# A change to a kernel

A Trainium2 kernel in Tile. Each change is traced through the code before it is run; then its result is given, and at the end why.

## The inputs

The reference program's inputs, by name, type and shape:

~~~text
x: float32 [16, 192, 32, 32]
L0_conv_ln_w: float32 [192]
L0_conv_ln_b: float32 [192]
L0_conv_w_up: float32 [192, 768]
L0_conv_b_up: float32 [768]
L0_conv_conv_k: float32 [384, 4]
L0_conv_conv_b: float32 [384]
L0_conv_w_q: float32 [384, 384]
L0_conv_w_k: float32 [384, 384]
L0_conv_w_i: float32 [1152, 12]
L0_conv_b_i: float32 [12]
L0_conv_w_f: float32 [1152, 12]
L0_conv_b_f: float32 [12]
L0_conv_skip: float32 [384]
L0_conv_mh_w: float32 [384]
L0_conv_mh_b: float32 [384]
L0_conv_w_down: float32 [384, 192]
L0_conv_b_down: float32 [192]
L0_conv_w_lin: float32 [192, 192]
L0_conv_b_lin: float32 [192]
L0_conv_conv2_w: float32 [192, 192, 3, 3]
L0_conv_conv2_b: float32 [192]
L0_conv_bn_g: float32 [192]
L0_conv_bn_b: float32 [192]
L1_conv_norm_w: float32 [192]
L1_conv_norm_b: float32 [192]
L1_conv_skip_scale: float32 [1]
L1_conv_in_proj_w: float32 [768, 192]
L1_conv_conv_w: float32 [384, 4]
L1_conv_conv_b: float32 [384]
L1_conv_x_proj_w: float32 [44, 384]
L1_conv_dt_proj_w: float32 [384, 12]
L1_conv_dt_proj_b: float32 [384]
L1_conv_A_log: float32 [384, 16]
L1_conv_D: float32 [384]
L1_conv_out_proj_w: float32 [192, 384]
L1_conv_proj_w: float32 [192, 192]
L1_conv_proj_b: float32 [192]
L2_conv_w: float32 [192, 1, 3, 3]
L2_conv_b: float32 [192]
L2_conv_gamma: float32 [192]
L2_conv_beta: float32 [192]
L3_conv_W_in: float32 [192, 768]
L3_conv_b_in: float32 [768]
L3_conv_conv_w: float32 [384, 1, 4, 4]
L3_conv_conv_b: float32 [384]
L3_conv_x_proj_w: float32 [4, 44, 384]
L3_conv_dt_proj_w: float32 [4, 384, 12]
L3_conv_dt_proj_b: float32 [4, 384]
L3_conv_A_log: float32 [4, 384, 16]
L3_conv_Ds: float32 [4, 384]
L3_conv_ln_g: float32 [384]
L3_conv_ln_b: float32 [384]
L3_conv_W_out: float32 [384, 192]
L3_conv_b_out: float32 [192]
L3_conv_dw_w: float32 [192, 1, 3, 3]
L3_conv_dw_b: float32 [192]
L3_conv_bn_g: float32 [192]
L3_conv_bn_b: float32 [192]
L3_conv_bn_mean: float32 [192]
L3_conv_bn_var: float32 [192]
L3_conv_pw_w: float32 [192, 192]
L3_conv_pw_b: float32 [192]
L3_conv_r_w: float32 [2, 192]
L3_conv_r_b: float32 [2]
~~~

## The kernel

This version passes the check below. Parts that the changes do not touch are left out, as marked.

~~~python
import math
import numpy as np
import concourse.bacc as bacc
import concourse.bass as bass
import concourse.tile as tile
from concourse import mybir
from concourse.bass_utils import run_bass_kernel_spmd
F32 = mybir.dt.float32
AF = mybir.ActivationFunctionType
ALU = mybir.AluOpType
AX = mybir.AxisListType
PSUM = bass.MemoryType.PSUM
DRAM = bass.MemoryType.DRAM
ADD, SUB, MUL, MAX, MIN, POW = ALU.add, ALU.subtract, ALU.mult, ALU.max, ALU.min, ALU.pow
C = 192
HP = 96
DI = 384
S = 1024
W = 32
NH, DH = 12, 32
NS, RK = 16, 12
XD = RK + 2 * NS
U = 512
# ... lines 24 to 26 left out
class Pack:
    def __init__(self, parts):
        self.parts, self.cols, self.at = parts, [], {}
    def add(self, name, a):
        a = np.asarray(a, np.float32)
        self.at[name] = (sum(c.shape[1] for c in self.cols), a.shape[1])
        self.cols.append(a)
# ... lines 34 to 75 left out
def lay_out(a):
# ... lines 77 to 147 left out
    arrays = {k: np.ascontiguousarray(v) for k, v in arrays.items()}
    return arrays, p96.at, p128.at, const.at, const0.at
# ... lines 150 to 176 stand in the diff
class Chunk:
    def __init__(self, unit, c, g):
        self.unit, self.c, self.g = unit, c, g
        self.tok = slice(c * 128, c * 128 + 128)
class Unit:
    def __init__(self, b, half, colmajor, rev, carry_in, carry_out):
        self.b, self.half, self.colmajor, self.rev = b, half, colmajor, rev
        self.carry_in, self.carry_out = carry_in, carry_out
        self.c, self.diag, self.ready = {}, {}, False
class Program:
    def __init__(self, tc, ins, out, at):
        self.tc, self.nc, self.ins, self.out = tc, tc.nc, ins, out
        self.at96, self.at128, self.atc, self.atc0 = at
        self.nb = ins["x"].shape[0]
# ... lines 191 to 193 left out
    def v128(self, name, i=0, n=1):
        o = self.at128[name][0]
        return self.p128[:, o + i : o + i + n]
    def k(self, name, parts=128):
        o, n = self.atc[name]
        return self.const[:parts, o : o + n]
# ... lines 200 to 212 left out
    def run(self):
        tc, nc = self.tc, self.nc
        with tc.tile_pool(name="const", bufs=1) as cp, tc.tile_pool(name="scratch", bufs=1, space=DRAM) as dp:
# ... lines 216 to 220 left out
            self.y2 = dp.tile([self.nb, HP, 2, S], F32, name="y2")
# ... lines 222 to 224 left out
            self.sz3 = dp.tile([2, 2, 128, 3, 512], F32, name="sz3")
            self.bn0 = cp.tile([HP, 2, 2], F32, name="bn0")
            self.bn2 = cp.tile([HP, 2, 2], F32, name="bn2")
# ... lines 228 to 242 left out
    def group_norm(self, pool, psum, x):
        nc = self.nc
        st = pool.tile([HP, 2, 2, 6], F32, name="gnst")
        mv = pool.tile([HP, 2, 2], F32, name="gnmv")
        for m in range(2):
# ... lines 248 to 253 stand in the diff
        nc.vector.tensor_copy(mean, ps[:HP, :2])
        d = pool.tile([HP, 2], F32, name="gnd")
        nc.vector.tensor_tensor(d, mv[:, :, 0], mean, SUB)
# ... lines 257 to 267 stand in the diff
        mean = psum.tile([128, 512], F32, name="mm")
        for i, x in enumerate(xs):
# ... lines 270 to 275 stand in the diff
            nc.scalar.activation(sq[:p, :n], o, AF.Square)
            nc.tensor.matmul(var[:p, :n], ones, sq[:p, :n], start=i == 0, stop=i == len(xs) - 1)
        nc.scalar.activation(var[:p, :n], var[:p, :n], AF.Ln, bias=self.k("eps", p))
# ... lines 279 to 284 stand in the diff
            tc.tile_pool(name="w0", bufs=1) as wp,
            tc.tile_pool(name="s0", bufs=2) as sp,
            tc.tile_pool(name="b0", bufs=2) as bp,
            tc.tile_pool(name="d0", bufs=3, space=DRAM) as dp,
            tc.tile_pool(name="ps0", bufs=2, space=PSUM) as psum,
        ):
            self.layer0_weights(wp, bp, psum)
            self.stats = wp.tile([HP, 2, 2 * self.nb, 6], F32, name="stats")
            self.unit, self.image = {}, {}
            n = self.nb * S // 128
            side = Side()
            for i in range(1, self.nb * S // U):
                side.add("front", self.layer0_front(i, sp, bp, dp, psum), NCH * i - 3.9, NCH * i - 1.2)
            for b in range(self.nb - 1):
                for j in range(4):
                    at = 8 * b + 9.2 + 1.9 * j
                    side.add("conv", self.layer0_conv2(b, j, bp, psum), at, at + 1.9)
            finish(self.layer0_front(0, sp, bp, dp, psum))
# ... lines 303 to 305 left out
            finish(self.layer0_scores(chunks[0], bp, psum))
# ... lines 307 to 324 left out
        ps = psum.tile([128, 512], F32, name="mm")
# ... lines 326 to 340 left out
            ps = psum.tile([128, 512], F32, name="mm")
# ... lines 342 to 356 left out
    def layer0_conv2(self, b, part, bp, psum):
# ... lines 358 to 360 left out
        ps = psum.tile([128, 512], F32, name="conv", bufs=1)
        for t in range(9):
            for k in range(2):
                r0 = 16 * i + t // 3
                nc.tensor.matmul(
                    ps[:HP], self.w_c2[:, k, t, m * HP : (m + 1) * HP],
                    yp[:, k, r0 : r0 + 16, t % 3 : t % 3 + W],
# ... lines 368 to 371 left out
        nc.scalar.activation(y, ps[:HP], AF.Identity, bias=self.v96("0conv2_b", m))
        nc.vector.bn_stats(self.stats[:, m, 2 * b + i], y)
        nc.sync.dma_start(self.y0[b, :, m, i * 512 : (i + 1) * 512], y)
    def layer0_front(self, i, sp, bp, dp, psum):
# ... lines 376 to 378 left out
        carry = None if first else self.unit[i - 1]
        if first:
# ... lines 381 to 397 stand in the diff
            nc.gpsimd.memset(xin[:, :, 0:3], 0.0)
        else:
            nc.gpsimd.tensor_copy(xin[:, :, 0:3], carry["xin"][:, :, U : U + 3])
        xact = bp.tile([128, 3, U], F32, name="xact")
        sz = bp.tile([128, 3, U], F32, name="sz")
        for t in range(6):
            ps = psum.tile([128, 512], F32, name="mm")
            for m in range(2):
                nc.tensor.matmul(ps, self.w_up[:, m, t * 128 : (t + 1) * 128], xn[:, m], start=m == 0, stop=m == 1)
            if t < 3:
                nc.scalar.activation(xin[:, t, 3:], ps, AF.Identity, bias=self.b_up[:, t : t + 1])
            else:
                nc.scalar.activation(sz[:, t - 3], ps, AF.Identity, bias=self.b_up[:, t : t + 1])
            yield
            if t < 3:
                cv = xact[:, t]
                nc.vector.tensor_scalar(
                    cv, xin[:, t, 0:U], self.v128("0conv_k", 4 * t), self.v128("0conv_b", t), MUL, ADD
                )
                for j in range(1, 4):
                    nc.vector.scalar_tensor_tensor(
                        cv, xin[:, t, j : j + U], self.v128("0conv_k", 4 * t + j), cv, MUL, ADD
# ... lines 420 to 422 left out
            ps = psum.tile([128, 512], F32, name="mm")
# ... lines 424 to 436 left out
        for w, name, scale in ((self.w_q, "q", 1.0), (self.w_k, "k", DH**-0.5)):
            o = unit[name] = bp.tile([128, 3, U], F32, name=name)
            for t in range(3):
                ps = psum.tile([128, 512], F32, name="mm")
# ... lines 441 to 463 left out
        ps = psum.tile([128, 512], F32, name="mm")
# ... lines 465 to 475 left out
        nc.scalar.activation(a, f, AF.Abs, bias=bf)
        nc.scalar.activation(a, a, AF.Exp, scale=-1.0)
        nc.scalar.activation(a, a, AF.Ln, bias=self.k("one", NH))
# ... lines 479 to 507 left out
        ps = psum.tile([128, 512], F32, name="mm")
# ... lines 509 to 540 left out
        ps = psum.tile([128, 512], F32, name="mm")
# ... lines 542 to 545 left out
        ps = psum.tile([128, 512], F32, name="mm")
# ... lines 547 to 552 left out
    def layer0_step(self, g, n, chunks, sp, bp, psum):
        nc = self.nc
        k, new = chunks.get(g), None
# ... lines 556 to 559 left out
        if k:
            ev = k.e.rearrange("p (i j) t -> p j i t", j=4)
            p = []
            for j in range(4):
                p.append(bp.tile([128, 3, 128], F32, name="p", bufs=3))
# ... lines 565 to 567 left out
            if g + 1 < n:
                i, c = divmod(g + 1, NCH)
                new = chunks[g + 1] = Chunk(self.unit[i], c, g + 1)
# ... lines 571 to 576 left out
                it = psum.tile([128, 512], F32, name="mm")
# ... lines 578 to 607 left out
    def layer0_state(self, k, vr, last, bp, psum):
        nc = self.nc
        ps = psum.tile([128, 512], F32, name="mm")
# ... lines 611 to 615 left out
        new = k.state = bp.tile([128, 3, 132], F32, name="state")
# ... lines 617 to 625 left out
    def layer0_norm(self, k, h, sp, bp):
        nc = self.nc
        x = h[:, :, :DH]
        mean = sp.tile([128, NH], F32, name="mhm")
# ... lines 630 to 642 left out
        nc.scalar.activation(var, var, AF.Exp, scale=-0.5)
# ... lines 644 to 649 left out
        ps = psum.tile([128, 512], F32, name="mm")
# ... lines 651 to 657 left out
        nc.gpsimd.tensor_tensor(ht, ht, k.unit["xs"][:, :, k.tok], ADD)
    def layer0_down(self, unit, psum):
# ... lines 660 to 662 left out
        rows = U // W
        for m in range(2):
            ps = psum.tile([128, 512], F32, name="mm")
# ... lines 666 to 669 left out
            nc.vector.scalar_tensor_tensor(
                yp[:, m, 1 + rows * u : 1 + rows * (u + 1), 1 : 1 + W],
                ps[:HP].rearrange("p (a b) -> p a b", b=W), self.v96("0b_down", m),
                unit["xl"][:, m].rearrange("p (a b) -> p a b", b=W), ADD, ADD,
            )
    def scan_rows(self, seen, w_x, n, bp, dp, psum):
# ... lines 676 to 678 left out
        ps = psum.tile([128, 512], F32, name="mm")
        for t in range(3):
            nc.tensor.matmul(ps[:m], w_x[t], seen[:, t], start=t == 0, stop=t == 2)
        dbl = bp.tile([m, 512], F32, name="dbl", bufs=n)
        nc.scalar.activation(dbl, ps[:m], AF.Identity, bias=self.k("ones_row", m))
# ... lines 684 to 690 stand in the diff
        bt = bp.tile([128, 4, n, NS], F32, name="bt", bufs=4)
# ... lines 692 to 698 stand in the diff
        ident = self.k("ident")
        dbl, row, bt = rows
# ... lines 701 to 703 left out
        for t in range(3):
            ps = psum.tile([128, 512], F32, name="mm")
            nc.tensor.matmul(ps, w_dt[:, t * 128 : (t + 1) * 128], dbl, start=True, stop=True)
            e = bp.tile([128, 512], F32, name="lnsq", bufs=1)
# ... lines 708 to 714 stand in the diff
            o = slice(j * 512, (j + 1) * 512)
            if new:
                rows = xc[:, :, 512 * u.half : 512 * u.half + 512]
                ps = psum.tile([128, 512], F32, name="mm")
# ... lines 719 to 722 left out
            ps = psum.tile([128, 512], F32, name="mm")
            for i in range(4):
# ... lines 725 to 731 stand in the diff
        ident = self.k("ident")
        steps = [(u, n) for u in units for n in range(NS)]
        xbt, xb, da, h = {}, {}, {}, {}
        last = []
        def in_order(ins):
            if last:
                self.tc.add_manual_dep(
                    ins.ins, last.pop(), mybir.DependencyInfo(mybir.DependencyClass.NoSync, mybir.DependencyReason.DATA)
                )
            last.append(ins.ins.name)
        def times_b(i):
            if i >= len(steps):
                return
            u, n = steps[i]
            assert u.ready
            t = xbt[i] = bp.tile([128, 3, DI], F32, name="xbt")
            for c in range(3):
                nc.scalar.activation(t[:, c], u.ut[:, c], AF.Copy, scale=u.bt[:, c, n : n + 1])
            c_n = u.c[n] = bp.tile([128, 512], F32, name="cb", bufs=4)
            nc.sync.dma_start(c_n, u.row[n : n + 1, :].partition_broadcast(128))
        def diagonals(i):
            if i >= len(steps):
# ... lines 754 to 788 left out
        def times_c(i):
            u, n = steps[i]
            if u.carry_out is not None:
                end = 0 if u.rev else 511
                nc.gpsimd.tensor_copy(u.carry_out[:, n], h[i][:, :, end])
            nc.gpsimd.tensor_tensor(h[i], h[i], u.c.pop(n)[:, None, :].to_broadcast([128, 3, 512]), MUL)
        def total(i, part):
# ... lines 796 to 833 left out
        ps = psum.tile([128, 512], F32, name="mm")
# ... lines 835 to 839 left out
    def layer12(self):
        tc = self.tc
        with (
            tc.tile_pool(name="w1", bufs=1) as wp,
            tc.tile_pool(name="s1", bufs=2) as sp,
            tc.tile_pool(name="b1", bufs=2) as bp,
            tc.tile_pool(name="d1", bufs=3, space=DRAM) as dp,
            tc.tile_pool(name="ps1", bufs=2, space=PSUM) as psum,
        ):
            self.layer1_weights(wp, dp, psum)
            self.rep = 18 * (W + 2), 6
            self.stats = wp.tile([HP, 2, 2 * self.nb, 6], F32, name="stats")
            self.image = {b: {} for b in range(self.nb)}
            side, units = Side(), []
            w_x = [self.w_x[:, t] for t in range(3)]
            def prep(u):
                xt = bp.tile([128, 4, DI], F32, name="xtok", bufs=1)
                xc = self.image[u.b]["xc"]
                rows = yield from self.scan_rows(xc[:, :, 512 * u.half : 512 * u.half + 512], w_x, 1, bp, dp, psum)
                yield from self.scan_prep(u, rows, 0, xc, xt, True, self.w_dt, bp, psum)
            carry = [wp.tile([128, NS, 3], F32, name=f"carry{i}") for i in range(2)]
            for b in range(self.nb):
                for half in range(2):
                    c = carry[b % 2]
                    u = Unit(b, half, False, False, c if half else None, None if half else c)
                    u.neg_a = lambda t, n: self.neg_a[:, t * NS + n : t * NS + n + 1]
                    u.finish = lambda y, u=u: self.layer1_sum(u, y, bp)
# ... lines 867 to 883 stand in the diff
            finish(self.layer1_conv(0, bp, psum))
            finish(prep(units[0]))
# ... lines 886 to 892 stand in the diff
        self.nc.scalar.copy(t.rearrange("p c d -> p (c d)"), y)
    def layer1_gated(self, u, bp, psum):
        nc = self.nc
        im = self.image[u.b]
        h = slice(512 * u.half, 512 * u.half + 512)
        for t in range(3):
            ps = self.untranspose(u.y, t, psum)
# ... lines 900 to 906 stand in the diff
        self.nc.gpsimd.tensor_tensor(
# ... lines 908 to 910 left out
    def replicas(self, bp, src, at, taps, n):
        tiles = []
        pitch = src.shape[1]
        for g in range(src.shape[0] // 32):
            t = bp.tile([128, self.rep[0]], F32, name="rep", bufs=self.rep[1])
            rows = bass.AP(src.tensor, src.offset + 32 * g * pitch + at, [[pitch, 32], [1, taps], [1, n]])
            self.nc.sync.dma_start(t[: 32 * taps, :n], rows)
            tiles.append(t[: 32 * taps])
        return tiles
    def depthwise(self, ps, blocks, reps, side):
        width = W + side - 1
        for r in range(side):
            for g, rep in enumerate(reps):
                seen = rep[:, : (15 + side) * width].rearrange("p (a b) -> p a b", b=width)[:, r : r + 16, :W]
                self.nc.tensor.matmul(
# ... lines 926 to 932 stand in the diff
        t = wp.tile([p, m_tiles], F32, name=name)
        ps = psum.tile([128, 512], F32, name="mm")
# ... lines 935 to 939 left out
        if bias is None:
            nc.vector.tensor_copy(t, ps[:p, :m_tiles])
        else:
            nc.vector.tensor_tensor(t, ps[:p, :m_tiles], bias, ADD)
# ... lines 944 to 946 left out
    def layer1_weights(self, wp, dp, psum):
# ... lines 948 to 952 left out
        self.w_proj = self.load(wp, "w1_proj", [HP, 2, C])
        self.b_in = self.fold_norm(wp, psum, self.w_in, 6, None, None, "1norm_w", "1norm_b", "b_in")
        self.b_proj = self.fold_norm(
            wp, psum, self.w_proj, 2, None, self.v96("1proj_b", 0, 2), "1norm_w", "1norm_b", "b_proj"
        )
        self.neg_a = wp.tile([128, 3 * NS], F32, name="neg_a")
        nc.scalar.activation(self.neg_a, self.v128("1A_log", 0, 3 * NS), AF.Exp)
        nc.vector.tensor_scalar(self.neg_a, self.neg_a, -1.0, None, MUL)
        self.t_conv = self.tap_blocks(wp, "t_conv", self.v128("1conv_r", 0, 12))
        self.t_dw = self.tap_blocks(wp, "t_dw", self.v96("2w_r", 0, 18))
        self.xin = [[dp.tile([128, 3 + S], F32, name=f"xin{i}{t}", bufs=1) for t in range(3)] for i in range(2)]
# ... lines 964 to 967 left out
        t = wp.tile([HP, 2, W + 2, W + 2], F32, name="xpad")
        nc.gpsimd.memset(t, 0.0)
        self.xpad = t
    def layer1_front(self, b, sp, bp, psum):
        nc = self.nc
        x = bp.tile([HP, 2, S], F32, name="x1", bufs=1)
# ... lines 974 to 1002 stand in the diff
                for m in range(2):
                    nc.tensor.matmul(
                        ps, self.w_in[:, m, t * 128 : (t + 1) * 128], xn[:, m, h], start=m == 0, stop=m == 1
                    )
# ... lines 1007 to 1013 stand in the diff
        xc = self.image[b]["xc"] = bp.tile([128, 3, S], F32, name="xc")
# ... lines 1015 to 1022 stand in the diff
                        ps[32 * g : 32 * g + 32], self.t_conv[:, 4 * t + g], rep[:, :512],
                        start=True, stop=True, skip_group_check=True,
                    )
                nc.vector.tensor_scalar(xc[:, t, h], ps, self.v128("1conv_b", t), None, ADD)
                yield
        self.silu(xc)
        yield
    def silu(self, x):
        self.nc.scalar.activation(x, x, AF.Silu)
        self.tc.keep_in_program_order(self.nc.scalar.preload_act_table_set(LNEXP))
    def layer1_gate(self, b, bp, psum):
        nc = self.nc
        xn = self.image[b]["xn"]
        assert b == 0 or "sz" not in self.image[b - 1]
        sz = bp.tile([128, 3, S], F32, name="sz", bufs=1)
        self.image[b]["sz"] = sz
        for t in range(3):
            for h in halves():
                ps = psum.tile([128, 512], F32, name="mm")
                for m in range(2):
                    nc.tensor.matmul(
# ... lines 1044 to 1050 stand in the diff
        nc = self.nc
# ... lines 1052 to 1058 stand in the diff
                for t in range(3):
                    nc.tensor.matmul(
                        ps[:HP], self.w_out[:, t, m * HP : (m + 1) * HP], sz[:, t, h], start=t == 0, stop=t == 2
                    )
# ... lines 1063 to 1117 stand in the diff
            tc.tile_pool(name="w3", bufs=1) as wp,
            tc.tile_pool(name="s3", bufs=2) as sp,
            tc.tile_pool(name="b3", bufs=2) as bp,
            tc.tile_pool(name="d3", bufs=3, space=DRAM) as dp,
            tc.tile_pool(name="ps3", bufs=2, space=PSUM) as psum,
        ):
            self.layer3_weights(wp, bp, dp)
            self.rep = 19 * (W + 3), 4
            self.image = {}
            side, units = Side(), []
            carry = [wp.tile([128, NS, 3], F32, name=f"carry{i}") for i in range(2)]
            for b in range(self.nb):
                for k in (0, 2, 1, 3):
                    rev = k >= 2
                    for j in range(2):
                        c = carry[len(units) // 2 % 2]
# ... lines 1134 to 1136 left out
                        u.finish = lambda y, u=u: self.layer3_sum(u, y, bp)
                        units.append(u)
            def prep(u):
                im = self.image[u.b]
                pair, q = u.k % 2, u.k // 2
                if u.k < 2 and u.half == 0:
                    im["xtok"] = bp.tile([128, 8, DI], F32, name="xtok", bufs=1)
                    if u.k == 0:
                        im["xrows"] = dp.tile([S, DI], F32, name="xrows")
                    else:
                        for c in range(8):
                            self.nc.sync.dma_start(
                                im["xtok"][:, c],
                                im["xrows"].rearrange("(h w) d -> w h d", w=W)[4 * c : 4 * c + 4],
                            )
                xt = im["xtok"][:, 4 * u.half : 4 * u.half + 4]
                if u.k < 2:
                    seen = im["xc"].rearrange("p t (h w) -> p t w h" if u.colmajor else "p t (h w) -> p t h w", w=W)
                    im["rows", u.half] = yield from self.scan_rows(
                        seen[:, :, 16 * u.half : 16 * u.half + 16, :],
                        [self.w_x[:, t, pair] for t in range(3)], 2, bp, dp, psum,
                    )
                yield from self.scan_prep(
                    u, im["rows", u.half], q, im["xc"], xt, u.k == 0,
                    self.w_dt[64 * q : 64 * q + XD + 1, pair], bp, psum,
                )
                if u.k == 0:
                    self.nc.sync.dma_start(
                        im["xrows"][512 * u.half : 512 * u.half + 512].rearrange("(c p) d -> p c d", p=128), xt
                    )
            for b in range(self.nb):
                at = 8 * NS * b
# ... lines 1169 to 1178 stand in the diff
                if b + 1 < self.nb:
                    side.add("prep", prep(units[8 * b + 8]), at + 114, at + 125)
            finish(self.layer3_front(0, sp, bp, dp, psum))
            finish(self.layer3_xc(0, bp, dp, psum))
            finish(prep(units[0]))
            self.scan_run(units, side, bp, psum)
            finish(self.layer3_columns(self.nb - 1, bp, psum))
            finish(self.layer3_tail(self.nb - 1, bp, psum))
    def layer3_sum(self, u, y, bp):
        im = self.image[u.b]
        if u.k < 2 and u.half == 0:
            im["sum"] = bp.tile([128, 8, DI], F32, name="ysum", bufs=1)
        t = im["sum"][:, 4 * u.half : 4 * u.half + 4].rearrange("p c d -> p (c d)")
# ... lines 1192 to 1195 left out
    def layer3_rows(self, b, bp, psum):
        im = self.image[b]
        v = im["v"] = bp.tile([128, 3, S], F32, name="v", bufs=1)
        for t in range(3):
            for i, h in enumerate(halves()):
                ps = self.untranspose(im["sum"][:, 4 * i : 4 * i + 4], t, psum)
# ... lines 1202 to 1205 left out
    def layer3_columns(self, b, bp, psum):
        im = self.image[b]
# ... lines 1208 to 1214 left out
    def layer3_weights(self, wp, bp, dp):
# ... lines 1216 to 1226 left out
        nc.vector.tensor_reduce(self.ds, self.v128("3Ds", 0, 12).rearrange("p (t k) -> p t k", k=4), AX.X, ADD)
        self.t_conv = dp.tile([3, 128, 16, 32], F32, name="t_conv3", bufs=1)
        for t in range(3):
            blocks = self.tap_blocks(bp, "taps", self.v128("3conv_r", 16 * t, 16), bufs=1)
# ... lines 1231 to 1240 left out
        self.xin = wp.tile([128, W + 3, W + 3], F32, name="xin3")
        nc.gpsimd.memset(self.xin, 0.0)
        self.xpad = wp.tile([HP, 2, W + 2, W + 2], F32, name="xpad3")
        nc.gpsimd.memset(self.xpad, 0.0)
    def layer3_front(self, b, sp, bp, dp, psum):
        nc = self.nc
        xpad = self.xpad
        x = bp.tile([HP, 2, S], F32, name="x3", bufs=1)
        nc.sync.dma_start(x, self.x2[b])
# ... lines 1250 to 1288 stand in the diff
                    nc.tensor.matmul(
                        ps[:HP], self.w_pw[:, k, m * HP : (m + 1) * HP], l[:, k], start=k == 0, stop=k == 1
# ... lines 1291 to 1313 stand in the diff
        xc = self.image[b]["xc"] = bp.tile([128, 3, S], F32, name="xc", bufs=1)
        scratch = {}
        def project(t):
            for i in range(2):
                ps = psum.tile([128, 512], F32, name="mm")
                for m in range(2):
                    nc.tensor.matmul(
                        ps, self.w_in[:, m, t * 128 : (t + 1) * 128],
                        xpad[:, m, 1 + 16 * i : 17 + 16 * i, 1 : 1 + W], start=m == 0, stop=m == 1,
                    )
                nc.scalar.activation(
# ... lines 1325 to 1348 stand in the diff
        nc = self.nc
        im = self.image.pop(b)
        wts, v = im["wts"], im["v"]
        for i, h in enumerate(halves()):
# ... lines 1353 to 1367 stand in the diff
                nc.sync.dma_start(x, self.x3[b, :, m, h])
                ps = psum.tile([128, 512], F32, name="mm")
                for t in range(3):
                    nc.tensor.matmul(
                        ps[:HP], self.w_out[:, t, m * HP : (m + 1) * HP], v[:, t, h], start=t == 0, stop=t == 2
# ... lines 1373 to 1379 stand in the diff
        xm = sp.tile([HP, 2], F32, name="xm")
        nc.vector.tensor_tensor(xm, d, r, MUL)
        for m in range(2):
            wide = sp.tile([HP, HP], F32, name="wide", bufs=1)
            nc.vector.tensor_copy(wide, xm[:, m : m + 1].to_broadcast([HP, HP]))
            nc.tensor.matmul(ps[:HP, :2], wide, self.v96("3r_w", 2 * m, 2), start=m == 0, stop=m == 1)
        e = sp.tile([HP, 2], F32, name="re")
        nc.vector.tensor_tensor(e, ps[:HP, :2], self.v96("3r_b", 0, 2), ADD)
        top = sp.tile([HP, 1], F32, name="rt")
        nc.vector.tensor_tensor(top, e[:, 0:1], e[:, 1:2], MAX)
        nc.vector.tensor_scalar(e, e, top, None, SUB)
        nc.scalar.activation(e, e, AF.Exp)
        nc.vector.tensor_tensor(top, e[:, 0:1], e[:, 1:2], ADD)
        nc.vector.reciprocal(top, top)
        nc.vector.tensor_scalar(e, e, top, None, MUL)
        return e
def kernel(**inputs):
    inputs = {k: np.asarray(v) for k, v in inputs.items()}
    arrays, *at = lay_out(inputs)
    nc = bacc.Bacc("TRN2", target_bir_lowering=False, num_devices=1)
    ins = {
        k: nc.dram_tensor(k, a.shape, mybir.dt.from_np(a.dtype), kind="ExternalInput").ap()
# ... lines 1402 to 1407 left out
    got = run_bass_kernel_spmd(nc, [arrays], core_ids=[0])
    return np.asarray(got.results[0]["out"]).reshape(shape)
~~~

## The check

Each version is built for the chip and then run in the instruction-level simulator with its race detector on. The run must end, and the outputs must be finite and agree with the reference within bounds. A version can fail by a data race, a semaphore race, a deadlock, NaN or inf, wrong values, a read of memory that it has not written, or a refusal by the build. The simulator fills memory that was never written with NaN and refuses most reads of bytes that still belong to an earlier tile. Tile gives a tile its slot at its first write; tiles of one tag take their slots in the order in which the code first writes them, while other ready work may be reordered; a deadlock over slots is found when the kernel is built. The race detector takes semaphore waits and drains, with what follows from them, as order. Queue order serves between TensorE's matmuls and transposes, except in the row-tile case below; on another engine it does not order a compute instruction's write after an earlier compute instruction's read, whatever the distance. It also counts as data races, when nothing orders them, two engines on one PSUM bank and 32-partition quadrant, reads included; two matmuls from different row tiles of one tiling mode into one bank and quadrant; and two Pool instructions in which different Q7 cores both read or both write the same 16 partitions, the cores being counted from each operand's start partition. A wait on an engine's compute instruction covers its earlier compute instructions. Most reads of SBUF or PSUM bytes last written under another tensor's name are refused, padding included.

## Change 1, to the kernel above

~~~diff
--- before.py
+++ after.py
@@ -150,27 +150,36 @@
 def halves(n=S, step=512):
     return [slice(i, i + step) for i in range(0, n, step)]
 def finish(steps):
-    for _ in steps:
-        pass
+    while True:
+        try:
+            next(steps)
+        except StopIteration as end:
+            return end.value
+class Wait:
+    def __init__(self, steps):
+        self.steps = steps
 class Side:
-    def __init__(self):
-        self.tasks, self.counts = [], {}
+    def __init__(self, total=24):
+        self.tasks, self.totals, self.total = [], {}, total
     def add(self, kind, steps, start, end):
-        self.tasks.append([kind, steps, start, end, 0])
+        self.tasks.append([kind, steps, start, end, 0, start])
     def tick(self, now):
         for task in self.tasks:
-            kind, steps, start, end, done = task
+            kind, steps, start, end, done, ready = task
             if now < start:
                 continue
-            share = self.counts.get(kind, 24) * (now - start) / (end - start)
-            while now >= end or task[4] < share:
+            share = self.totals.get(kind, self.total) * (now - start) / (end - start)
+            while now >= end or (task[4] < share and now >= task[5]):
                 try:
-                    next(steps)
+                    got = next(steps)
                 except StopIteration:
-                    self.counts[kind] = task[4] + 1
+                    self.totals[kind] = task[4] + 1
                     task[0] = None
                     break
-                task[4] += 1
+                if isinstance(got, Wait):
+                    task[5] = now + got.steps
+                else:
+                    task[4] += 1 if got is None else got
         self.tasks = [t for t in self.tasks if t[0] is not None]
     def close(self):
         self.tick(float("inf"))
@@ -248,6 +257,7 @@
             for i, h in enumerate(halves()):
                 nc.vector.bn_stats(st[:, m, i], x[:, m, h])
             nc.vector.bn_aggr(mv[:, m], st[:, m].rearrange("p a b -> p (a b)"))
+            yield 1
         ps = psum.tile([128, 512], F32, name="mm")
         nc.tensor.matmul(ps[:HP, :2], self.k("group", HP), mv[:, :, 0], start=True, stop=True)
         mean = pool.tile([HP, 2], F32, name="gnmean")
@@ -257,11 +267,13 @@
         q = pool.tile([HP, 2], F32, name="gnq")
         nc.vector.tensor_tensor(q, d, d, MUL)
         nc.vector.tensor_tensor(q, q, mv[:, :, 1], ADD)
+        yield 1
         ps = psum.tile([128, 512], F32, name="mm")
         nc.tensor.matmul(ps[:HP, :2], self.k("group", HP), q, start=True, stop=True)
         r = pool.tile([HP, 2], F32, name="gnr")
         nc.vector.tensor_scalar(r, ps[:HP, :2], EPS, None, ADD)
         self.pow_mhalf(r)
+        yield 1
         return mean, r, d
     def layer_norm(self, pool, psum, xs, outs, ones, p, n):
         nc = self.nc
@@ -270,6 +282,7 @@
             nc.tensor.matmul(mean[:p, :n], ones, x, start=i == 0, stop=i == len(xs) - 1)
         for x, o in zip(xs, outs):
             nc.vector.tensor_tensor(o, x, mean[:p, :n], SUB)
+        yield len(xs)
         var = psum.tile([128, 512], F32, name="mm")
         for i, o in enumerate(outs):
             sq = pool.tile([128, 512], F32, name="lnsq", bufs=1)
@@ -279,6 +292,7 @@
         nc.scalar.activation(var[:p, :n], var[:p, :n], AF.Exp, scale=-0.5)
         for o in outs:
             nc.vector.tensor_tensor(o, o, var[:p, :n], MUL)
+        yield len(xs)
     def layer0(self):
         tc = self.tc
         with (
@@ -381,17 +395,17 @@
             x = self.image[b] = bp.tile([HP, 2, S], F32, name="x", bufs=1)
             nc.sync.dma_start(x, self.ins["x"][b].rearrange("(m p) t -> p m t", p=HP))
             yield
-            mean, r, _ = self.group_norm(sp, psum, x)
+            mean, r, _ = finish(self.group_norm(sp, psum, x))
             for m in range(2):
                 nc.vector.tensor_scalar(x[:, m], x[:, m], mean[:, m : m + 1], r[:, m : m + 1], SUB, MUL)
             yield
         x = self.image[b]
         tok = slice(u * U, (u + 1) * U)
         xn = bp.tile([HP, 2, U], F32, name="xn", bufs=1)
-        self.layer_norm(
+        finish(self.layer_norm(
             bp, psum, [x[:, m, tok] for m in range(2)], [xn[:, m] for m in range(2)],
             self.k("ones192", HP), HP, U,
-        )
+        ))
         yield
         xin = bp.tile([128, 3, U + 3], F32, name="xin")
         if first:
@@ -684,7 +698,7 @@
         row = dp.tile([n, NS, 512], F32, name="row", bufs=5)
         for q in range(n):
             nc.sync.dma_start(row[q], dbl[64 * q + RK + NS : 64 * q + XD])
-        yield
+        yield 2.6
         ps = psum.tile([128, 4, 128], F32, name="mm")
         for c in range(4):
             nc.tensor.transpose(ps[:, c, :m], dbl[:, c * 128 : (c + 1) * 128], ident[:m, :m])
@@ -692,7 +706,7 @@
         nc.vector.tensor_copy(
             bt, ps.rearrange("p c (q r) -> p c q r", r=64)[:, :, :n, RK : RK + NS]
         )
-        yield
+        yield 0.5
         return dbl, row, bt
     def scan_prep(self, u, rows, q, xc, xt, new, w_dt, bp, psum):
         nc = self.nc
@@ -708,7 +722,7 @@
             nc.scalar.activation(e, ps, AF.Exp)
             nc.scalar.activation(e, e, AF.Ln, bias=self.k("one"))
             nc.vector.scalar_tensor_tensor(u.dt[:, t], e, 20.0, ps, MIN, MAX)
-            yield
+            yield 1
         u.ut = bp.tile([128, 4, DI], F32, name="ut")
         flat, xflat = u.ut.rearrange("p c d -> p (c d)"), xt.rearrange("p c d -> p (c d)")
         for j in range(3):
@@ -725,7 +739,7 @@
                 c, t = divmod(4 * j + i, 3)
                 nc.tensor.transpose(ps[:, i * 128 : (i + 1) * 128], u.dt[:, t, c * 128 : (c + 1) * 128], ident)
             nc.vector.tensor_tensor(flat[:, o], xflat[:, o], ps, MUL)
-            yield
+            yield 1.3 if new else 0.8
         u.ready = True
     def scan_run(self, units, side, bp, psum):
         nc = self.nc
@@ -867,17 +881,20 @@
                     units.append(u)
             for b in range(self.nb):
                 at = 2 * NS * b
+                side.add("prep", prep(units[2 * b + 1]), at + 1, at + 13)
                 if b:
-                    side.add("gate", self.layer1_gated(units[2 * b - 1], bp, psum), at + 2, at + 4)
-                    side.add("out", self.layer1_out(b - 1, bp, psum), at + 4, at + 6)
-                side.add("prep", prep(units[2 * b + 1]), at + 1, at + 13)
-                side.add("silu", self.layer1_gate(b, bp, psum), at + 6, at + 10)
+                    side.add("gate", self.layer1_gated(units[2 * b - 1], bp, psum), at + 2, at + 3.5)
+                    side.add("out", self.layer1_out(b - 1, bp, psum), at + 3.5, at + 8)
+                side.add("silu", self.layer1_gate(b, bp, psum), at + 8, at + 12.5)
+                if b + 1 < self.nb:
+                    side.add("front", self.layer1_front(b + 1, sp, bp, psum), at + 12.5, at + 20)
                 if b:
-                    side.add("tail", self.layer12_tail(b - 1, sp, bp, dp, psum), at + 6, at + 17)
+                    side.add("tail", self.layer1_tail(b - 1, sp, bp, dp, psum), at + 13.5, at + 25)
+                side.add("gate", self.layer1_gated(units[2 * b], bp, psum), at + 18, at + 21)
                 if b + 1 < self.nb:
-                    side.add("front", self.layer1_front(b + 1, sp, bp, psum), at + 10.5, at + 17)
-                    side.add("conv", self.layer1_conv(b + 1, bp, psum), at + 17, at + 26)
-                side.add("gate", self.layer1_gated(units[2 * b], bp, psum), at + 18, at + 22)
+                    side.add("conv", self.layer1_conv(b + 1, bp, psum), at + 20, at + 26)
+                if b:
+                    side.add("layer 2", self.layer2(b - 1, bp, psum), at + 25.5, at + 34)
                 if b + 1 < self.nb:
                     side.add("prep", prep(units[2 * b + 2]), at + 26, at + 30)
             finish(self.layer1_front(0, sp, bp, psum))
@@ -886,7 +903,8 @@
             self.scan_run(units, side, bp, psum)
             finish(self.layer1_gated(units[-1], bp, psum))
             finish(self.layer1_out(self.nb - 1, bp, psum))
-            finish(self.layer12_tail(self.nb - 1, sp, bp, dp, psum))
+            finish(self.layer1_tail(self.nb - 1, sp, bp, dp, psum))
+            finish(self.layer2(self.nb - 1, bp, psum))
             self.batch_norm(sp, "2gamma", "2beta", self.bn2)
     def layer1_sum(self, u, y, bp):
         t = u.y = bp.tile([128, 4, DI], F32, name="ysum", bufs=1)
@@ -900,7 +918,7 @@
             o = bp.tile([128, 512], F32, name="o")
             nc.vector.scalar_tensor_tensor(o, im["xc"][:, t, h], self.v128("1D", t), ps, MUL, ADD)
             nc.gpsimd.tensor_tensor(im["sz"][:, t, h], im["sz"][:, t, h], o, MUL)
-            yield
+            yield 1
     def tap_blocks(self, pool, name, vec, bufs=None):
         p, n = vec.shape
         t = pool.tile([p, n, 32], F32, name=name, bufs=bufs)
@@ -926,7 +944,7 @@
                     ps[32 * g : 32 * g + 32], blocks[:, g * side + r], seen,
                     start=r == 0, stop=r == side - 1, skip_group_check=True,
                 )
-            yield
+            yield 0.9
     def fold_norm(self, wp, psum, w, m_tiles, bias_in, bias, wname, bname, name):
         nc = self.nc
         p = w.shape[2] // m_tiles
@@ -974,29 +992,26 @@
         nc.sync.dma_start(x, self.ins["x"][b].rearrange("(m p) t -> p m t", p=HP))
         xf = bp.tile([HP, 2, S], F32, name="xf", bufs=1)
         nc.sync.dma_start(xf, self.y0[b])
-        yield
+        yield Wait(1)
         for m in range(2):
             for h in halves():
-                ps = psum.tile([128, 512], F32, name="mm")
-                nc.scalar.activation(
-                    xf[:, m, h], xf[:, m, h], AF.Identity, bias=self.bn0[:, m, 1:2], scale=self.bn0[:, m, 0:1]
-                )
-                nc.vector.scalar_tensor_tensor(ps[:HP], xf[:, m, h], 0.01, xf[:, m, h], MUL, MAX)
-                nc.vector.tensor_tensor(x[:, m, h], x[:, m, h], ps[:HP], ADD)
-            yield
+                v = xf[:, m, h]
+                nc.scalar.activation(v, v, AF.Identity, bias=self.bn0[:, m, 1:2], scale=self.bn0[:, m, 0:1])
+                nc.vector.scalar_tensor_tensor(v, v, 0.01, v, MUL, MAX)
+                nc.vector.tensor_tensor(x[:, m, h], x[:, m, h], v, ADD)
+                yield 0.5
         nc.sync.dma_start(self.x1[b], x)
-        mean, r, _ = self.group_norm(sp, psum, x)
+        mean, r, _ = yield from self.group_norm(sp, psum, x)
         for m in range(2):
             nc.vector.tensor_scalar(xf[:, m], x[:, m], mean[:, m : m + 1], r[:, m : m + 1], SUB, MUL)
         nc.sync.dma_start(self.xf1[b], xf)
-        yield
+        yield 1
         xn = x
         for h in halves():
-            self.layer_norm(
+            yield from self.layer_norm(
                 bp, psum, [xf[:, m, h] for m in range(2)], [xn[:, m, h] for m in range(2)],
                 self.k("ones192", HP), HP, 512,
             )
-            yield
         for t in range(3):
             for h in halves():
                 ps = psum.tile([128, 512], F32, name="mm")
@@ -1007,7 +1022,7 @@
                 o = bp.tile([128, 512], F32, name="o")
                 nc.scalar.activation(o, ps, AF.Identity, bias=self.b_in[:, t : t + 1])
                 nc.sync.dma_start(self.xin[b % 2][t][:, 3 + h.start : 3 + h.stop], o)
-                yield
+                yield 1.7
         self.image[b]["xn"] = xn
     def layer1_conv(self, b, bp, psum):
         nc = self.nc
@@ -1015,8 +1030,7 @@
         for t in range(3):
             for h in halves():
                 reps = self.replicas(bp, self.xin[b % 2][t], h.start, 4, 512)
-                for _ in range(8):
-                    yield
+                yield Wait(0.7)
                 ps = psum.tile([128, 512], F32, name="mm")
                 for g, rep in enumerate(reps):
                     nc.tensor.matmul(
@@ -1044,7 +1058,7 @@
                         ps, self.w_in[:, m, DI + t * 128 : DI + (t + 1) * 128], xn[:, m, h], start=m == 0, stop=m == 1
                     )
                 nc.vector.tensor_scalar(sz[:, t, h], ps, self.b_in[:, t + 3 : t + 4], None, ADD)
-                yield
+                yield 1.7
         self.silu(sz)
         yield
     def layer1_out(self, b, bp, psum):
@@ -1052,7 +1066,7 @@
         sz = self.image[b].pop("sz")
         x = self.image[b]["xt"] = bp.tile([HP, 2, S], F32, name="xt", bufs=1)
         nc.sync.dma_start(x, self.xf1[b])
-        yield
+        yield Wait(0.5)
         for h in halves():
             for m in range(2):
                 ps = psum.tile([128, 512], F32, name="mm")
@@ -1063,55 +1077,55 @@
                 nc.vector.scalar_tensor_tensor(
                     x[:, m, h], x[:, m, h], self.v96("1skip_scale"), ps[:HP], MUL, ADD
                 )
-                yield
-    def layer12_tail(self, b, sp, bp, dp, psum):
-        nc = self.nc
-        x = self.image.pop(b)["xt"]
+                yield 2.6
+    def layer1_tail(self, b, sp, bp, dp, psum):
+        nc = self.nc
+        x = self.image[b].pop("xt")
         for h in halves():
-            self.layer_norm(
+            yield from self.layer_norm(
                 bp, psum, [x[:, m, h] for m in range(2)], [x[:, m, h] for m in range(2)],
                 self.k("ones192", HP), HP, 512,
             )
-            yield
-            o = []
+            o, ps = [], []
             for m in range(2):
                 o.append(bp.tile([128, 512], F32, name="o"))
                 nc.sync.dma_start(o[m][:HP], self.x1[b, :, m, h])
             for m in range(2):
-                ps = psum.tile([128, 512], F32, name="mm")
+                ps.append(psum.tile([128, 512], F32, name="mm"))
                 for k in range(2):
                     nc.tensor.matmul(
-                        ps[:HP], self.w_proj[:, k, m * HP : (m + 1) * HP], x[:, k, h], start=k == 0, stop=k == 1
+                        ps[m][:HP], self.w_proj[:, k, m * HP : (m + 1) * HP], x[:, k, h], start=k == 0, stop=k == 1
                     )
+            for m in range(2):
                 nc.vector.scalar_tensor_tensor(
-                    o[m][:HP], ps[:HP], self.b_proj[:, m : m + 1], o[m][:HP], ADD, ADD
-                )
-            yield
-            for m in range(2):
-                nc.vector.tensor_copy(x[:, m, h], o[m][:HP])
-            yield
+                    x[:, m, h], ps[m][:HP], self.b_proj[:, m : m + 1], o[m][:HP], ADD, ADD
+                )
+            yield 3.4
         nc.sync.dma_start(self.x2[b], x)
-        mean, r, _ = self.group_norm(sp, psum, x)
+        mean, r, _ = yield from self.group_norm(sp, psum, x)
         for m in range(2):
             nc.vector.tensor_scalar(
                 self.xpad[:, m, 1 : 1 + W, 1 : 1 + W], x[:, m].rearrange("p (a b) -> p a b", b=W),
                 mean[:, m : m + 1], r[:, m : m + 1], SUB, MUL,
             )
-        xr = dp.tile([2, HP, (W + 2) ** 2], F32, name="xr2")
+        xr = self.image[b]["xr"] = dp.tile([2, HP, (W + 2) ** 2], F32, name="xr2")
         nc.sync.dma_start(xr.rearrange("m p t -> p m t"), self.xpad.rearrange("p m a b -> p m (a b)"))
-        yield
+        yield 1
+    def layer2(self, b, bp, psum):
+        nc = self.nc
+        xr = self.image.pop(b)["xr"]
         for m in range(2):
             for i in range(2):
                 reps = self.replicas(bp, xr[m], 16 * i * (W + 2), 3, 18 * (W + 2) - 2)
-                for _ in range(6):
-                    yield
+                yield Wait(0.7)
                 ps = psum.tile([128, 512], F32, name="mm")
                 yield from self.depthwise(ps, self.t_dw[:, 9 * m : 9 * m + 9], reps, 3)
                 y2 = bp.tile([128, 512], F32, name="o")[:HP]
                 nc.scalar.activation(y2, ps[:HP], AF.Identity, bias=self.v96("2b", m))
+                yield 0.2
                 nc.vector.bn_stats(self.stats[:, m, 2 * b + i], y2)
                 nc.sync.dma_start(self.y2[b, :, m, i * 512 : (i + 1) * 512], y2)
-                yield
+                yield 0.2
     def layer3(self):
         tc = self.tc
         with (
@@ -1169,10 +1183,15 @@
                 if b:
                     side.add("columns", self.layer3_columns(b - 1, bp, psum), at + 2, at + 8)
                     side.add("tail", self.layer3_tail(b - 1, bp, psum), at + 8, at + 36)
+                else:
+                    side.add("local", self.layer3_local(0, sp, bp, psum), 3, 33)
+                    side.add("z", self.layer3_z(0, bp, psum), 5, 35)
                 for j in range(1, 8):
                     side.add("prep", prep(units[8 * b + j]), at + 16 * j - 14, at + 16 * j - 3)
                 if b + 1 < self.nb:
-                    side.add("front", self.layer3_front(b + 1, sp, bp, dp, psum), at + 37, at + 77)
+                    side.add("front", self.layer3_front(b + 1, sp, bp, dp, psum), at + 36.5, at + 45)
+                    side.add("local", self.layer3_local(b + 1, sp, bp, psum), at + 45, at + 77)
+                    side.add("z", self.layer3_z(b + 1, bp, psum), at + 46, at + 78)
                 side.add("rows", self.layer3_rows(b, bp, psum), at + 66, at + 74)
                 if b + 1 < self.nb:
                     side.add("xc", self.layer3_xc(b + 1, bp, dp, psum), at + 78, at + 112)
@@ -1250,39 +1269,43 @@
         for m in range(2):
             y2 = bp.tile([128, 3, 512], F32, name="tmp", bufs=1).rearrange("p a b -> p (a b)")[:HP, :S]
             nc.sync.dma_start(y2, self.y2[b, :, m])
-            yield
-            yield
+            yield Wait(0.7)
             for h in halves():
-                ps = psum.tile([128, 512], F32, name="mm")[:HP]
-                nc.scalar.activation(ps, y2[:, h], AF.Relu, bias=self.bn2[:, m, 1:2], scale=self.bn2[:, m, 0:1])
-                nc.vector.scalar_tensor_tensor(x[:, m, h], ps, 6.0, x[:, m, h], MIN, ADD)
-            yield
-        mean, r, d = self.group_norm(sp, psum, x)
+                nc.scalar.activation(
+                    y2[:, h], y2[:, h], AF.Relu, bias=self.bn2[:, m, 1:2], scale=self.bn2[:, m, 0:1]
+                )
+                nc.vector.scalar_tensor_tensor(x[:, m, h], y2[:, h], 6.0, x[:, m, h], MIN, ADD)
+                yield 1
+        mean, r, d = yield from self.group_norm(sp, psum, x)
         for m in range(2):
             nc.vector.tensor_scalar(
                 xpad[:, m, 1 : 1 + W, 1 : 1 + W], x[:, m].rearrange("p (a b) -> p a b", b=W),
                 mean[:, m : m + 1], r[:, m : m + 1], SUB, MUL,
             )
-        yield
+        yield 1
         xr = dp.tile([2, HP, (W + 2) ** 2], F32, name="xr2")
         nc.sync.dma_start(xr.rearrange("m p t -> p m t"), xpad.rearrange("p m a b -> p m (a b)"))
-        wts = self.router(sp, psum, d, r)
+        self.image[b] = {"x": x, "xr": xr, "d": d, "r": r}
+    def layer3_local(self, b, sp, bp, psum):
+        nc = self.nc
+        im = self.image[b]
+        x, xr = im.pop("x"), im.pop("xr")
+        wts = im["wts"] = self.router(sp, psum, im.pop("d"), im.pop("r"))
         wb = sp.tile([HP, 2], F32, name="wb")
         nc.vector.tensor_scalar(wb, self.v96("3b_out", 0, 2), wts[:, 0:1], None, MUL)
         nc.vector.scalar_tensor_tensor(wb, self.v96("3pw_b", 0, 2), wts[:, 1:2], wb, MUL, ADD)
-        yield
+        yield 0.5
         for i, h in enumerate(halves()):
             l = bp.tile([128, 3, 512], F32, name="tmp", bufs=1)[:HP]
             for m in range(2):
                 reps = self.replicas(bp, xr[m], 16 * i * (W + 2), 3, 18 * (W + 2) - 2)
-                for _ in range(6):
-                    yield
+                yield Wait(1.5)
                 ps = psum.tile([128, 512], F32, name="mm")
                 yield from self.depthwise(ps, self.t_dw[:, 9 * m : 9 * m + 9], reps, 3)
                 nc.scalar.activation(
                     l[:, m], ps[:HP], AF.Relu, bias=self.l_bn[:, 1, m : m + 1], scale=self.l_bn[:, 0, m : m + 1]
                 )
-                yield
+                yield 0.2
             for m in range(2):
                 ps = psum.tile([128, 512], F32, name="mm")
                 for k in range(2):
@@ -1291,23 +1314,22 @@
                     )
                 nc.scalar.activation(ps[:HP], ps[:HP], AF.Identity, bias=wb[:, m : m + 1], scale=wts[:, 1:2])
                 nc.vector.tensor_tensor(x[:, m, h], x[:, m, h], ps[:HP], ADD)
-                yield
+                yield 1.7
         nc.sync.dma_start(self.x3[b], x)
+    def layer3_z(self, b, bp, psum):
+        nc = self.nc
         for i in range(2):
-            sz = bp.tile([128, 3, 512], F32, name="tmp", bufs=1)
             for t in range(3):
                 ps = psum.tile([128, 512], F32, name="mm")
                 for m in range(2):
                     nc.tensor.matmul(
                         ps, self.w_in[:, m, DI + t * 128 : DI + (t + 1) * 128],
-                        xpad[:, m, 1 + 16 * i : 17 + 16 * i, 1 : 1 + W], start=m == 0, stop=m == 1,
+                        self.xpad[:, m, 1 + 16 * i : 17 + 16 * i, 1 : 1 + W], start=m == 0, stop=m == 1,
                     )
-                nc.vector.tensor_scalar(sz[:, t], ps, self.v128("3b_in", t + 3), None, ADD)
-                yield
-            self.silu(sz)
-            nc.sync.dma_start(self.sz3[b % 2, i], sz)
-            yield
-        self.image[b] = {"wts": wts}
+                z = bp.tile([128, 512], F32, name="xt")
+                nc.vector.tensor_scalar(z, ps, self.v128("3b_in", t + 3), None, ADD)
+                nc.sync.dma_start(self.sz3[b % 2, i, :, t], z)
+                yield 1.7
     def layer3_xc(self, b, bp, dp, psum):
         nc = self.nc
         xpad, xin = self.xpad, self.xin
@@ -1325,24 +1347,24 @@
                     xin[:, 1 + 16 * i : 17 + 16 * i, 1 : 1 + W], ps.rearrange("p (a b) -> p a b", b=W),
                     AF.Identity, bias=self.v128("3b_in", t),
                 )
-                yield
+                yield 1.7
             scratch[t] = dp.tile([128, (W + 3) ** 2], F32, name="xr")
             nc.sync.dma_start(scratch[t], xin.rearrange("p a b -> p (a b)"))
         yield from project(0)
+        yield Wait(0.7)
         for t in range(3):
             blocks = bp.tile([128, 16, 32], F32, name="taps", bufs=1)
             nc.sync.dma_start(blocks, self.t_conv[t])
             for i, h in enumerate(halves()):
                 reps = self.replicas(bp, scratch[t], 16 * i * (W + 3), 4, 19 * (W + 3) - 3)
-                yield
                 if i == 0 and t < 2:
                     yield from project(t + 1)
-                for _ in range(7 if i == 0 and t < 2 else 9):
-                    yield
+                else:
+                    yield Wait(1.8)
                 ps = psum.tile([128, 512], F32, name="mm")
                 yield from self.depthwise(ps, blocks, reps, 4)
                 nc.vector.tensor_scalar(xc[:, t, h], ps, self.v128("3conv_b", t), None, ADD)
-                yield
+                yield 0.2
         self.silu(xc)
         yield
     def layer3_tail(self, b, bp, psum):
@@ -1353,15 +1375,15 @@
             sz = bp.tile([128, 3, 512], F32, name="tmp", bufs=1)
             nc.sync.dma_start(sz, self.sz3[b % 2, i])
             vs = [v[:, t, h] for t in range(3)]
-            self.layer_norm(bp, psum, vs, vs, self.k("ones384"), 128, 512)
-            yield
+            yield from self.layer_norm(bp, psum, vs, vs, self.k("ones384"), 128, 512)
+            self.silu(sz)
             for t in range(3):
                 nc.scalar.activation(
                     v[:, t, h], v[:, t, h], AF.Identity, bias=self.v128("3ln_b", t), scale=self.v128("3ln_g", t)
                 )
-            yield
+                yield 0.4
             nc.gpsimd.tensor_tensor(v[:, :, h], v[:, :, h], sz, MUL)
-            yield
+            yield 0.4
         for m in range(2):
             for h in halves():
                 x = bp.tile([HP, 512], F32, name="xt")
@@ -1373,7 +1395,7 @@
                     )
                 nc.vector.scalar_tensor_tensor(x, ps[:HP], wts[:, 0:1], x, MUL, ADD)
                 nc.sync.dma_start(self.out[b, m * HP : (m + 1) * HP, h], x)
-                yield
+                yield 2.6
     def router(self, sp, psum, d, r):
         nc = self.nc
         ps = psum.tile([128, 512], F32, name="mm")
~~~

### Trace

1. The diff in order.
 - `finish` returns the generator's value. `Wait` is new. `Side` weighs yields and keeps a ready time in `task[5]`.
 - `group_norm` and `layer_norm` become generators (tags gnst to gnr, lnsq, mm).
 - `layer0_front` wraps both in `finish`.
 - `scan_rows`, `scan_prep`, `layer1_gated` and `depthwise` get weighted yields.
 - The layer 1 schedule is moved, and `layer12_tail` is split into `layer1_tail` and `layer2`.
 - `layer1_front` does its leaky step in SBUF `xf`, not PSUM. `layer1_conv` and `layer1_out` use `Wait`.
 - `layer1_tail` holds two `mm` tiles and writes `x` directly; `xr` goes through `self.image[b]`.
 - `layer3_front` is split into front, local and z; z stages in tag `xt` and writes `sz3[b % 2, i, :, t]`.
 - `layer3_xc` waits differently. `layer3_tail` now does the silu.

2. Are any generators left undriven? The printed callers are `finish(self.group_norm(...))`, `finish(self.layer_norm(...))` in layer 0, and `yield from` in `layer1_front`, `layer1_tail`, `layer3_front` and `layer3_tail`. `return mean, r, d` reaches its caller through `end.value` or through `yield from`. `layer0_norm` is a separate function. Every printed call is driven.

3. Can `tick` drop work? With `now >= end` the loop ignores both the share and `task[5]`, so a task is complete at the first tick at or past its end. A `Wait` changes only the ready time. A yielded None counts 1. Tasks run in list order, so when one's end equals another's start, the earlier added one completes first.

4. Layer 1 order by hand, image b. The out task (3.5 to 8) follows gate (2 to 3.5) and is added after it. `layer1_gate(b)` starts at 8, where `assert ... "sz" not in self.image[b - 1]` holds because `layer1_out` popped it. Front(b+1) starts at 12.5, when the gate task has read `xn` (tag x1, one slot). Conv(b+1) starts at 20, where front must be complete and is earlier in the list, so `xin[(b+1) % 2]` is written. Prep of unit 2b+2 starts at 26, after conv. Gate of unit 2b is 18 to 21, after silu at 12.5, and unit 2b+1 claims the one `ysum` slot only about step 32.

5. Who provides `xr`? `xr = self.image[b]["xr"] = dp.tile(...)` is set by `layer1_tail`, which ends at 25; `layer2` pops it from 25.5. At the end the two `finish` calls stand in that order. `xt` is popped by `layer1_tail`, and the next `layer1_out` claims its slot at the next image's 3.5, equal to 35.5 here.

6. Two PSUM tiles at once: can `layer1_tail` jam? `ps[0]` and `ps[1]` take both `mm` slots. The write to `x[:, 0, h]` must follow the `ps[1]` matmul that reads it, so `ps[0]` cannot be released before `ps[1]` has a slot. A third `mm` tile held across yields, whose release needed tag `o`, would close a cycle, because `o[0]` and `o[1]` fill that tag. Such a holder is `depthwise` in `layer2`, from 25.5 to 34, which is 2 in the next image. The tail runs 13.5 to 25. `layer1_conv` yields only before its `psum.tile` and after its read. The printed prep steps, `layer_norm` and `group_norm` all read their PSUM before yielding. No overlap, so no cycle. All four matmuls precede both writes in code, so the values read are the old ones.

7. Tag `rep` in layer 1 has 6 slots. Conv takes 128 / 32 = 4 and layer 2 takes 96 / 32 = 3, so 7 could be wanted between 25.5 and 26. After the first conv, `totals["conv"]` is 8: six groups, one after silu, plus one. Group k starts near 20 + 0.75k with fine ticks: the first at 20, a middle one at 22.25, the sixth at 23.75, done about 24.5. The tick spacing is in left-out lines; if it is half or whole steps, a group costs 1.0 and the sixth starts about 25. So at 25.5 conv holds at most its last four copies. Layer 2's third copy then waits for a conv matmul that needs only already loaded copies and an `mm` slot. Layer 2's own PSUM tile comes after `Wait(0.7)`, past 26, when conv and its silu have been issued. The seventh tile is delayed rather than deadlocked.

8. Statistics tags: front(b+1) and tail(b-1) overlap from 13.5 to 20, each holding one `gnst`, `gnmv`, `gnmean`, `gnd`, `gnq`, `gnr`. The pool has 2 slots and no third caller is live. `lnsq` (1 slot) is written and read with no yield between.

9. `layer1_front` arithmetic: `nc.vector.scalar_tensor_tensor(v, v, 0.01, v, MUL, MAX)` is max(0.01v, v), same as before. All operands start at partition 0 in SBUF, which avoids the quadrant hang that the Trainium skill's VectorE page describes. `xn = x` is overwritten while the `x1` store may still read it; that is a tile dependency that Tile orders. Layer 3 does likewise with `y2`: Relu in place, then min 6 and add.

10. Layer 3 lifetimes. `layer3_front` sets `self.image[b] = {"x", "xr", "d", "r"}`, and `layer3_xc` adds `xc` without replacing the dict. For b = 0, local is 3 to 33 and z is 5 to 35; front(1) claims the one `x3` and `tmp` slots and rewrites `xpad` from 36.5. For b+1, front ends at 45 where local begins, added in that order; z ends at 78 where `layer3_xc` starts reading the same `xpad`. With 4 `rep` slots, local (3 copies) is over by 77 and xc (4 copies) starts at 78, so they never share.

11. Does `wts` survive? Tag `re` has 2 slots. wts(b) is used by tail(b) at 8 to 36 of the next image; wts(b+1) was made at 45 of this one; the third comes at 45 of the next. Two live at most. `d` and `r` pass only from front to local.

12. `sz3`: z writes `[128, 512]` into `sz3[b % 2, i, :, t]` for t = 0..2 and i = 0, 1, covering all of each `[128, 3, 512]` block. `layer3_tail` loads the block whole, then `self.silu(sz)`. It is raw z, silu'd exactly once. Parity: tail(b-1) reads until 36, z(b+1) writes from 46. Tag `xt` goes from 96 to 128 partitions at the same 2 KiB each, so no SBUF growth. The multiply on Pool follows the silu of the same tile.

13. `layer3_xc`: `project(t + 1)` rewrites `xin` after the store of `scratch[t]`, tracked. The four copies of one group are consumed before the next group's, so one stream fills 4 slots without waiting on itself. Its PSUM tile is held across `depthwise` yields, but printed preps need only the second slot and release it unaided.

14. Weighing: no fault was followed to a failure. The riskiest new access is the pair of `mm` tiles with the direct write to `x[:, m, h]`; it is closed by `layer2` starting at `at + 25.5`, after the tail's `at + 25`. The remaining doubt lies in left-out scan lines and the slot pressure on `rep` near 25.5. The forecast is a pass.

Verdict before the run: it passes the check (chance of passing: 80 in 100).

### Result

The version passed the check. It also gave the right result on a Trainium2 chip.

## Why change 1 passed

A near version deadlocked:

~~~text
DeadlockException: Deadlock detected!
Tile xt_23692 (needed by I-23693, InstDMACopy from kernel.py::1068) is waiting for a slot of tag 'xt' (without tag= or offset=, a tile's tag is its name) of pool 'b1' (bufs=1); all of that tag's slots are held by xt_21645.
Tile x1_24213 (needed by I-24214, InstDMACopy from kernel.py::992) is waiting for a slot of tag 'x1' (without tag= or offset=, a tile's tag is its name) of pool 'b1' (bufs=1); all of that tag's slots are held by x1_22166.
[cut]
~~~

From that version to this one:

~~~diff
--- before.py
+++ after.py
@@ -1091,5 +1091,4 @@
                 o.append(bp.tile([128, 512], F32, name="o"))
                 nc.sync.dma_start(o[m][:HP], self.x1[b, :, m, h])
-            yield Wait(0.5)
             for m in range(2):
                 ps.append(psum.tile([128, 512], F32, name="mm"))
~~~

The easiest place to break is `layer1_tail`. It fills both slots of tag `o` by DMA and then needs both slots of `mm`. `o[0]` is freed only after the write to `x[:, 0, h]`, which must follow the `ps[1]` matmul that reads the same `x[:, 0, h]`. So both `mm` slots must come before any `o` slot returns.

In this version no yield stands between `o.append(...)` and the two `scalar_tensor_tensor` writes, so no other task's claims fall inside.

The near version has `yield Wait(0.5)` exactly there. `layer1_front` (`at + 12.5` to `at + 20`) or `layer1_gated` (`at + 18` to `at + 21`) can then take an `mm` tile and next want an `o`. That `o` waits for the tail, and the tail's `ps[1]` waits for that `mm` tile: a cycle. Which task closed it is likely one of these two; the printed message is cut.

The message shows the consequence. `xt_21645`, which the tail reads, is never freed, so the next image's `xt_23692` waits, and `x1_24213` waits on `x1_22166`. The slot-order rule comes from the checker's description, and the cycle from the code.

The trace in hindsight. The forecast was right. Step 6 decided it: it found the two `mm` tiles and the full `o` tag, but looked only for an outside `mm` tile "held across yields". `layer1_front` yields with no `mm` held and still closes the cycle if the tail yields after claiming `o`. The unbroken stretch from the `o` claims to both writes is the missing reason; step 14's "closed by `layer2` starting at `at + 25.5`" covers only the `layer2` case.

Step 7 is false in "the sixth starts about 25": the share is 0 at 20, so half steps start it at 25.5 and whole steps at 26, where the end forces completion. Its tick spacing rested on left-out lines. The pass settles the doubt about `rep` slots for the build.

To carry over. When a task takes every slot of one tag and then needs every slot of a second, check that no yield lies between the first claim and the releasing instruction, against each interleaved task that claims the two tags in the other order.
